# A change to a kernel

A Trainium2 kernel in raw Bass. Each change is traced through the code before it is run; then its result is given, and at the end why.

## The inputs

From the reference program:

~~~python
kernel_name = 'mk_seq_postln_d2_jaxref_r8_9fad40'
~~~

The reference program's inputs, by name, type and shape:

~~~text
L0_attn_x: float32 [32, 256, 128]
L0_attn_Wq: float32 [128, 128]
L0_attn_Wk: float32 [128, 128]
L0_attn_Wv: float32 [128, 128]
L0_attn_Wp: float32 [128, 128]
L0_attn_bp: float32 [128]
L0_attn_rel_embed: float32 [256, 128]
L0_ffn_router_w: float32 [128, 14]
L0_ffn_rms_w: float32 [14, 128]
L0_ffn_w1: float32 [14, 128, 256]
L0_ffn_w2: float32 [14, 256, 128]
L0_ffn_rms_w_s: float32 [2, 128]
L0_ffn_w1_s: float32 [2, 128, 256]
L0_ffn_w2_s: float32 [2, 256, 128]
L1_attn_ln1_g: float32 [128]
L1_attn_ln1_b: float32 [128]
L1_attn_Wk: float32 [128, 128]
L1_attn_Wv: float32 [128, 128]
L1_attn_Wr: float32 [128, 128]
L1_attn_Wo: float32 [128, 128]
L1_attn_time_decay: float32 [128]
L1_attn_time_first: float32 [128]
L1_attn_mix_k: float32 [128]
L1_attn_mix_v: float32 [128]
L1_attn_mix_r: float32 [128]
L1_attn_ln2_g: float32 [128]
L1_attn_ln2_b: float32 [128]
L1_attn_Wfk: float32 [128, 512]
L1_attn_Wfv: float32 [512, 128]
L1_attn_Wfr: float32 [128, 128]
L1_ffn_ln1_w: float32 [128]
L1_ffn_ln1_b: float32 [128]
L1_ffn_in_proj_w: float32 [384, 128]
L1_ffn_in_proj_b: float32 [384]
L1_ffn_out_proj_w: float32 [128, 128]
L1_ffn_out_proj_b: float32 [128]
L1_ffn_ln2_w: float32 [128]
L1_ffn_ln2_b: float32 [128]
L1_ffn_router_w: float32 [8, 128]
L1_ffn_w1: float32 [8, 128, 256]
L1_ffn_w2: float32 [8, 256, 128]
~~~

## The kernel

This version passes the check below. Parts that the changes do not touch are left out, as marked.

~~~python
from contextlib import ExitStack
import concourse.bass as bass
from concourse import mybir
ALU = mybir.AluOpType
ACT = mybir.ActivationFunctionType
AX = mybir.AxisListType
F32 = mybir.dt.float32
BF16 = mybir.dt.bfloat16
I32 = mybir.dt.int32
P = 128
B, T, D = 32, 256, 128
TOK = B * T
BLK = T // P
NPG = P // B
NT = TOK // P
NH, HD = 16, 8
W = P + T
QUAD = 4
# ... lines 19 to 25 left out
    def sb(name, shape, dt=F32):
        return ctx.enter_context(nc.sbuf_tensor(f"{tag}_{name}", shape, dt))
# ... lines 28 to 30 left out
    def sem(name):
        handle = ctx.enter_context(nc.semaphore(f"{tag}_{name}"))
        numbers.append(handle.num)
        return handle
# ... lines 35 to 49 left out
class Core:
    def __init__(self, nc, ctx, a):
        self.nc, self.a = nc, a
        sb = lambda name, shape, dt=F32: ctx.enter_context(nc.sbuf_tensor(name, shape, dt))
        dr = lambda name, shape, dt=F32: nc.dram_tensor(name, shape, dt, kind="Internal").ap()
        self.ident = sb("ident", [P, P])
        self.neg_half = sb("neg_half", [P, 2])
        self.rows = sb("rows", [P, NT, D])
        self.moments = sb("row_moments", [P, NT, 2])
        self.qk_heads = dr("qk_heads", [B, D, 2 * T])
        self.tokens = dr("tokens", [TOK, D])
# ... lines 61 to 66 stand in the diff
        self.gates_out = ctx.enter_context(nc.semaphore("moe1_gates_out"))
        self.indirect = {phase: [ctx.enter_context(nc.semaphore(f"{phase}{u}")) for u in range(n)]
                         for phase, n in (("moe0_taken", TAKEN), ("moe0_gathered", 4),
                                          ("moe1_taken", FETCHED), ("moe1_scattered", HELD))}
        self.shear = dr("shear", [NQ, P, QUAD * W + P])
def setup(nc, c):
    with ExitStack() as ctx:
        sb, psum, sem = scope(nc, ctx, "setup")
# ... lines 75 to 78 left out
        def _(pool):
# ... lines 80 to 82 left out
            nc.gpsimd.affine_select(out=c.ident[:, :], in_=c.ident[:, :], compare_op=ALU.not_equal,
                                    fill=1.0, base=0, pattern=[[-1, P]], channel_multiplier=1)
# ... lines 85 to 94 left out
class Heads:
    SLOTS, AHEAD, RAWS, MV, STORES = 3, 9, 3, 32, 4
    def __init__(self, nc, ctx):
        sb, psum, sem = scope(nc, ctx, "heads")
        self.values = sb("values", [P, NT, NH, HD + 1])
# ... lines 100 to 107 left out
        self.qk_in = [sem(f"qk_in{s}") for s in range(self.SLOTS)]
# ... lines 109 to 112 left out
def load_heads(sp, c, heads, t, slot):
    rows = c.qk_heads[t]
    for g in range(QUAD):
        sp.dma_start(heads.qk[32 * g:32 * g + HD, slot, :, 1:], of_group(rows, g)).then_inc(heads.qk_in[slot], 16)
# ... lines 117 to 123 left out
def mask_future(nc, pool, heads, no, ring):
    pool.wait_ge(heads.rel_moved, 2 * no + 2)
    for b in range(BLK):
        future = heads.raw[:, ring, :, b * P + 1:(b + 1) * P]
        m = nc.gpsimd.affine_select(out=future, in_=future, compare_op=ALU.is_ge, fill=-BIG, base=1 - P,
                                    pattern=[[0, QUAD], [1, P - 1]], channel_multiplier=1)
    m.then_inc(heads.masked, 1)
def project_heads(nc, c, heads):
    a = c.a
    PART = heads.STORES
    values, qk, stored = heads.values, heads.qk_out, heads.stored
    with ExitStack() as ctx:
        sb, psum, sem = scope(nc, ctx, "project")
        wq, wk, wv = (sb(n, [P, D]) for n in ("w_query", "w_key", "w_value"))
        xt = [sb(f"xt{u}", [P, PART * T]) for u in range(2)]
        qk_bank, v_bank = ([psum(f"{n}{u}") for u in range(2)] for n in ("qk_bank", "v_bank"))
        weights_in, x_in = sem("weights_in"), [sem(f"x_in{u}") for u in range(2)]
        qk_made, v_made, qk_out, v_out = (sem(n) for n in ("qk_made", "v_made", "qk_out", "v_out"))
# ... lines 142 to 149 left out
        def _(sp):
            for u in range(2):
                sp.dma_start(xt[u][:, :], a["x_t"][:, u * PART * T:(u + 1) * PART * T]).then_inc(x_in[u], 16)
# ... lines 153 to 155 left out
            def store(i, u, more):
# ... lines 157 to 170 left out
                if more:
                    sp.wait_ge(v_made, PART * (2 * i + u + 1))
                    sp.dma_start(xt[u][:, :], a["x_t"][:, bass.ds((2 * i + u + 2) * PART * T, PART * T)]).then_inc(x_in[u], 16)
# ... lines 174 to 182 left out
        def _(pe):
# ... lines 184 to 197 left out
            for i in range(PARTS // 2):
                for u in range(2):
                    pe.wait_ge(x_in[u], 16 * i + 16)
                    for j in range(PART):
# ... lines 202 to 205 left out
                        wait_past(pe, v_out, t - 1)
# ... lines 207 to 211 left out
                        mm.then_inc(v_made, 1)
# ... lines 213 to 215 left out
        def _(act):
# ... lines 217 to 224 left out
            for g in range(QUAD):
                rows, at = of_group(a["rel_t"], g), slice(32 * g, 32 * g + HD)
                act.dma_start(heads.e[at, :, 1:P], rows[:, :, P + 1:T]).then_inc(e_in, 16)
                act.dma_start(heads.e[at, :, P + 1:W], rows[:, :, 1:T]).then_inc(e_in, 16)
            for i in range(PARTS // 2):
                for u in range(2):
                    for j in range(PART):
# ... lines 232 to 234 left out
                        nc.scalar.copy(qk[j][:, :], qk_bank[j % 2][:, :]).then_inc(qk_out, 1)
# ... lines 236 to 255 left out
def wait_past(eng, sem, value):
    if not isinstance(value, int) or value > 0:
        eng.wait_ge(sem, value)
def attend_relative(nc, c, heads_in):
    a = c.a
    values, qk_st, e_st = heads_in.values, heads_in.qk, heads_in.e
# ... lines 262 to 264 left out
    SLOTS, AHEAD, RAWS, MV = heads_in.SLOTS, heads_in.AHEAD, heads_in.RAWS, heads_in.MV
    LAG, RING = 4, 8
    STEPS = NH // 2
# ... lines 268 to 271 left out
    FOLD = NQ // 2
    with ExitStack() as ctx:
        sb, psum, sem = scope(nc, ctx, "attend")
        wp, bias = sb("w_out", [P, D]), sb("b_out", [P, D])
        score, prob_t = (sb(n, [P, RING, W]) for n in ("score", "prob_t"))
# ... lines 277 to 284 left out
        s_bank, t_bank, o_bank = [psum(f"score_bank{j}") for j in range(3)], [psum(f"turn_bank{j}") for j in range(2)], psum("out_bank")
        consts_in, x_in = sem("consts_in"), sem("x_in")
        qk_made, summed, first_centred, centred, turned, exped, pv_done = (
            sem(n) for n in ("qk_made", "summed", "first_centred", "centred", "turned", "exped", "pv_done"))
        extra_made, drained, v_ready, outs_ready, recip_done, biased = (
# ... lines 290 to 340 left out
        def _(pe):
# ... lines 342 to 366 left out
            def bank_free(t, what):
                at = order.index(what)
# ... lines 369 to 392 left out
            def extra(t, what):
# ... lines 394 to 406 left out
                else:
                    half = int(what[-1])
# ... lines 409 to 413 left out
            def mix(t, s, v):
                quad = (s // 2 - 2) % NQ
                at = t - (s < 4)
                pe.wait_ge(exped, NH * at + QUAD * (quad + 1))
                if quad == 0:
                    pe.wait_ge(v_ready, at + 1)
                if quad % 2 == 0:
                    wait_past(pe, outs_ready, 2 * at + quad // 2)
                now = v_now[(v - (s < 4)) % 3]
                lo = quad % 2 * T
                for g in range(QUAD):
                    m = QUAD * quad + g
                    nc.tensor.matmul(o_bank[MV * g:MV * (g + 1), lo:lo + T], now[:, 0, m, :], prob_t[:, m % RING, 0:T],
                                     start=True, stop=False)
                for g in range(QUAD):
                    m = QUAD * quad + g
                    mm = nc.tensor.matmul(o_bank[MV * g:MV * (g + 1), lo + P:lo + T], now[:, 1, m, :], prob_t[:, m % RING, T:W],
                                          start=False, stop=True)
                mm.then_inc(pv_done, 1)
            def batch(t):
                v = t % 3
                first, last = t == 0, t == B
# ... lines 436 to 456 left out
        def _(act):
# ... lines 458 to 475 left out
            def batch(t):
                first, last = t == 0, t == B
# ... lines 478 to 624 left out
TOPK = 2
# ... lines 626 to 629 left out
GRP = 4
GROUPS, TAKEN, LOADED = 2, 8, 4
# ... lines 632 to 638 left out
FETCHED, HELD = 16, 24
# ... lines 640 to 648 left out
def along(ap, k):
    return ap.unsqueeze(1).broadcast_to([ap.shape[0], k, ap.shape[1]])
# ... lines 651 to 656 left out
        sb = lambda what, shape, dt=F32: ctx.enter_context(nc.sbuf_tensor(f"{name}_{what}", shape, dt))
# ... lines 658 to 664 left out
        sb = lambda what, shape, dt=F32: ctx.enter_context(nc.sbuf_tensor(f"{self.name}_{what}", shape, dt))
# ... lines 666 to 675 left out
        sb = lambda what, shape, dt=F32: ctx.enter_context(nc.sbuf_tensor(f"pair_{what}", shape, dt))
        self.take, self.put = sb("take", [P, PAIR_STEPS], I32), sb("put", [P, PAIR_STEPS], I32)
# ... lines 678 to 681 left out
        sb = lambda what, shape: ctx.enter_context(nc.sbuf_tensor(f"shared_{what}", shape, F32))
        sem = lambda what: kept.enter_context(nc.semaphore(f"shared_{what}"))
# ... lines 684 to 687 left out
        self.weights_in, self.scaled, self.made, self.ready, self.acc_done, self.acc_out, self.added = (
            sem(x) for x in ("weights_in", "scaled", "made", "ready", "acc_done", "acc_out", "added"))
# ... lines 690 to 724 left out
        rows = self.c.rows[:, BLK * t:BLK * (t + 1), :].rearrange("p j d -> p (j d)")
# ... lines 726 to 729 left out
        sb, psum, sem = scope(nc, ctx, f"{ex.name}_gate")
# ... lines 731 to 735 left out
    PART = 16
    with ExitStack() as ctx:
        sb, psum, sem = scope(nc, ctx, f"{ex.name}_score")
# ... lines 739 to 905 left out
def choose_experts(nc, c, ex, logit, shared):
# ... lines 907 to 912 left out
    with ExitStack() as ctx:
        sb, psum, sem = scope(nc, ctx, f"{ex.name}_choose")
        earlier_f, earlier, every = sb("earlier_f", [P, P]), sb("earlier", [P, P], BF16), sb("every", [P, P], BF16)
# ... lines 916 to 932 left out
        half = NT // 2
        PART = 4
        COLS, S = PART * TOPK, ex.group_steps
# ... lines 936 to 945 left out
        filled, made, vector_did, exped, ranked = sem("filled"), sem("made"), sem("vector_did"), sem("exped"), sem("ranked")
# ... lines 947 to 1139 left out
def route(nc, c, ex, shared):
    a = c.a
    S, CH, RING, DEEP = ex.group_steps, 4, 8, 3
    STEPS = GROUPS * S
    CHUNKS = -(-STEPS // CH)
    LISTED = NT // GROUPS * TOPK
    with ExitStack() as ctx:
        sb, psum, sem = scope(nc, ctx, f"{ex.name}_route")
# ... lines 1148 to 1304 left out
def choose_pairs(nc, c, ex, pairs, logit, groups):
    n, S = ex.n, PAIR_STEPS
    COLS = 8
# ... lines 1308 to 1317 left out
    with ExitStack() as ctx:
        sb, psum, sem = scope(nc, ctx, "pairs")
# ... lines 1320 to 1348 left out
        filled, made, vector_did, exped = sem("filled"), sem("made"), sem("vector_did"), sem("exped")
        counted, copied, ranked, totalled = sem("counted"), sem("copied"), sem("ranked"), sem("totalled")
# ... lines 1351 to 1354 left out
        def _(pool):
# ... lines 1356 to 1359 left out
            nc.gpsimd.affine_select(out=back_f[:, :], in_=back_f[:, :], compare_op=ALU.is_ge, fill=0.0,
                                    base=0, pattern=[[-1, P]], channel_multiplier=1).then_inc(made, 1)
# ... lines 1362 to 1407 left out
        def _(dve):
# ... lines 1409 to 1513 left out
            for k in range(PARTS):
# ... lines 1515 to 1517 left out
                for j in range(COLS):
                    col = k * COLS + j
# ... lines 1520 to 1551 left out
def route_pairs(nc, c, ex, pairs, out):
    S, BATCH, RING, DEEP, LEAD, LAG = PAIR_STEPS, 8, 12, 3, 14, 10
# ... lines 1554 to 1556 left out
    with ExitStack() as ctx:
        sb, psum, sem = scope(nc, ctx, "duo")
# ... lines 1559 to 1577 left out
        def _(pool):
            pool.wait_ge(c.tokens_out[ex.name], 16 * 4 * NPG)
            pool.wait_ge(c.gates_out, 16 * 4 * NPG)
            def gather(s):
                wait_past(pool, turned, s - FETCHED + 1)
                wait_past(pool, added, s - FETCHED + 1)
                nc.gpsimd.indirect_dma_start(rows_sb[:, s % FETCHED, :], None, c.pair_rows,
                                             bass.IndirectOffsetOnAxis(pairs.take[:, s:s + 1], 0)).then_inc(fetched[s % FETCHED], 16)
# ... lines 1586 to 1606 left out
        def _(pe):
# ... lines 1608 to 1635 left out
            for s in range(S):
# ... lines 1637 to 1642 left out
                at = 2 * s % LOADED
                output(s, experts[at:at + 2])
        @block.scalar
        def _(act):
            def rows_transposed(s):
                act.wait_ge(turned, s + 1)
                wait_past(act, hid_made, s - DEEP + 1)
                nc.scalar.copy(rows_t[s % DEEP][:, :], turn_bank[s % 2][:, 0:P]).then_inc(rows_ready, 1)
# ... lines 1651 to 1679 left out
        def _(dve):
# ... lines 1681 to 1693 left out
            def spread(s):
                dve.wait_ge(added, s + 1)
                wait_past(dve, moments_done, s)
                nc.vector.bn_stats(stats[:, :], total[:, s % HELD, :]).then_inc(stats_done, 1)
# ... lines 1698 to 1704 left out
            def keep(s):
# ... lines 1706 to 1708 left out
                at = s % HELD
# ... lines 1710 to 1712 left out
            for s in range(S + LAG):
# ... lines 1714 to 1717 left out
                if s < S:
                    spread(s)
# ... lines 1720 to 1723 left out
class BatchConstants:
    HB, LOADS = 4, 16 * 6
    def __init__(self, nc, ctx):
        self.nc = nc
# ... lines 1728 to 1734 stand in the diff
        sp.dma_start(self.w_in[:, :], a["in_proj_t"]).then_inc(self.loaded, 16)
        sp.dma_start(self.b_in[:, :], a["in_proj_b"]).then_inc(self.loaded, 16)
        sp.dma_start(self.w_out[:, :], a["out_proj_t"]).then_inc(self.loaded, 16)
        sp.dma_start(self.out_bias[:, :], a["out_proj_b"].broadcast_to([P, D])).then_inc(self.loaded, 16)
        load_columns(sp, a, ("attn1_ln_w", "attn1_ln_b"), self.cols, self.loaded)
    def masks(self, pool):
        self.nc.gpsimd.memset(self.of_a[:, :], 1.0).then_inc(self.made, 1)
        pool.wait_ge(self.made, 1)
        self.nc.gpsimd.affine_select(out=self.of_a[:, :], in_=self.of_a[:, :], compare_op=ALU.is_ge, fill=0.0, base=0,
                                pattern=[[-P // self.HB, self.HB]], channel_multiplier=1).then_inc(self.made, 1)
        pool.wait_ge(self.made, 2)
        self.nc.gpsimd.affine_select(out=self.of_a[:, :], in_=self.of_a[:, :], compare_op=ALU.is_ge, fill=0.0, base=P // self.HB - 1,
                                pattern=[[P // self.HB, self.HB]], channel_multiplier=-1).then_inc(self.made, 1)
        work = self.of_head[:, :, :]
        self.nc.gpsimd.memset(work, 1.0).then_inc(self.made, 1)
        pool.wait_ge(self.made, 4)
        self.nc.gpsimd.affine_select(out=work, in_=work, compare_op=ALU.is_ge, fill=0.0, base=0,
                                pattern=[[-self.HB * HD, self.HB], [-HD, self.HB]], channel_multiplier=1).then_inc(self.made, 1)
# ... lines 1753 to 1768 stand in the diff
                                        channel_multiplier=1)
        s.then_inc(self.made, 1)
def recur(nc, c, choice, groups, fixed):
# ... lines 1772 to 1775 left out
    with ExitStack() as ctx:
        sb, psum, sem = scope(nc, ctx, "recur")
        raw, w_now, w_old = (sb(x, [P, 3, D]) for x in ("w_raw", "w_now", "w_old"))
        w_out, w_r = sb("w_out", [P, D]), sb("w_r", [P, D])
# ... lines 1780 to 1785 left out
        e_k, half_tanh, gated, both = ([sb(f"{x}{u}", [P, T]) for u in range(2)] for x in ("e_k", "half_tanh", "gated", "both"))
# ... lines 1787 to 1800 left out
        z_ready, turned, xn_ready, made, exped, tanhed, o_made = (
            sem(x) for x in ("z_ready", "turned", "xn_ready", "made", "exped", "tanhed", "o_made"))
# ... lines 1803 to 1805 left out
        z2_ready, turned2, yn_ready, both_ready, r2_made, k_made, rectified, squared, tanhed2, v_made, gated2_done, totalled, kept = (
# ... lines 1807 to 1822 left out
        def _(sp):
# ... lines 1824 to 1826 left out
            sp.dma_start(w_out[:, :], a["rwkv_wo"]).then_inc(loaded, 16)
# ... lines 1828 to 1830 left out
            def regroup(t):
                sp.wait_ge(stored[t % DEEP], 16 * (t // DEEP + 1))
                sp.dma_start(groups[t::B, :, 0:D + 1], c.x3[t].rearrange("(g n) d -> n g d", n=NPG)).then_inc(regrouped, 16)
# ... lines 1834 to 1844 left out
        def _(pe):
# ... lines 1846 to 1852 left out
            def project(t):
                u = t % 2
                pe.wait_ge(xn_ready, t + 1)
                wait_past(pe, exped, t - 1)
# ... lines 1857 to 1863 left out
            def output(t):
# ... lines 1865 to 1871 left out
                mm.then_inc(o_made, 1)
# ... lines 1873 to 1895 left out
            def values(t):
# ... lines 1897 to 1903 left out
                mm.then_inc(v_made, 1)
# ... lines 1905 to 1920 left out
        def _(act):
# ... lines 1922 to 1941 left out
            def normalise_row(t):
                rows = c.rows[:, BLK * t:BLK * (t + 1), :]
# ... lines 1944 to 2010 left out
        def _(dve):
# ... lines 2012 to 2016 left out
            def first_sum(t):
                dve.wait_ge(gathered[t % GOT], 16 * BLK * TOPK * (t // GOT + 1))
                wait_past(dve, summed, t)
                for j in range(BLK):
                    at = BLK * t + j
# ... lines 2022 to 2025 left out
            def second_sum(t):
                dve.wait_ge(half_summed, t + 1)
                for j in range(BLK):
                    at = BLK * t + j
# ... lines 2030 to 2033 left out
            def spread(k, t, src):
                for j in range(BLK):
                    s = nc.vector.bn_stats(stats[k][:, j, :], src[:, j, :])
                s.then_inc(stats_done[k], 1)
# ... lines 2038 to 2058 left out
            def weigh(t):
                dve.wait_ge(exped, t + 1)
# ... lines 2061 to 2072 left out
            def add_output(t):
                dve.wait_ge(o_made, t + 1)
# ... lines 2075 to 2088 left out
            def gate(t):
                dve.wait_ge(tanhed, t + 1)
                dve.wait_ge(ratio_done, t + 1)
                wait_past(dve, o_made, t - 1)
                nc.vector.scalar_tensor_tensor(out=gated[t % 2][:, :], in0=half_tanh[t % 2][:, :], scalar=1.0, in1=ratio[:, :],
                                               op0=ALU.add, op1=ALU.mult).then_inc(gated_done, 1)
            def gate_second(t):
                dve.wait_ge(tanhed2, t + 1)
                dve.wait_ge(v_made, t + 1)
                wait_past(dve, totalled, t)
                nc.vector.scalar_tensor_tensor(out=gated2[:, :], in0=half_tanh2[:, :], scalar=1.0, in1=out_bank[:, T:T + BLK * D],
                                               op0=ALU.add, op1=ALU.mult).then_inc(gated2_done, 1)
            def add_second(t):
# ... lines 2102 to 2104 left out
                nc.vector.tensor_tensor(sums, sums, gated2[:, :], ALU.add).then_inc(totalled, 1)
# ... lines 2106 to 2115 left out
            nc.vector.tensor_scalar(w_out[:, :], w_out[:, :], 0.5, None, ALU.mult).then_inc(folded, 1)
# ... lines 2117 to 2119 left out
            nc.vector.tensor_copy(decay_row[:, :], keep[:, 0:1].broadcast_to([P, T])).then_inc(folded, 1)
            dve.wait_ge(folded, 4)
            for i in turns:
# ... lines 2123 to 2161 left out
                if live(i - 5):
                    dve.wait_ge(totalled, i - 4)
                    spread(2, i - 5, total[(i - 5) % SUMS])
        @block.gpsimd
        def _(pool):
            def gather(t, m):
                if m == 0:
                    wait_past(pool, summed, t - GOT + 1)
                at = BLK * TOPK * t + m
                nc.gpsimd.indirect_dma_start(got[t % GOT][:, m, :], None, c.expert_out[0:choice.slot_rows, :],
                                             bass.IndirectOffsetOnAxis(choice.slots[:, at:at + 1], 0)).then_inc(gathered[t % GOT], 16)
# ... lines 2173 to 2204 left out
            fixed.masks(pool)
def attend_batches(nc, c, groups, fixed, ex, logit, scale, bias):
    a = c.a
    HB = fixed.HB
    SLOTS = 4
    STEPS = NT // SLOTS
    C = SLOTS * P
    soft = Count("peak", "centred")
# ... lines 2213 to 2234 stand in the diff
        turn_bank, q_bank, k_bank, v_bank, s_bank, p_bank, o_bank, x_bank = (
            psum(x) for x in ("turn_bank", "q_bank", "k_bank", "v_bank", "s_bank", "p_bank", "o_bank", "x_bank"))
        folded = sem("folded")
        n, PART = ex.n, 16
# ... lines 2239 to 2241 left out
        zt, shifted, minus_half = sb("zt", [P, C]), sb("shifted", [P, SLOTS]), sb("minus_half", [P, SLOTS])
        router_in, experts_in, halves_set, aggregated, eps_added, rooted, rows_normed = (
            sem(x) for x in ("router_in", "experts_in", "halves_set", "aggregated", "eps_added", "rooted", "rows_normed"))
        rows_turned, rows_moved, scored, logits_kept, router_ready, bias_kept = (
            sem(x) for x in ("rows_turned", "rows_moved", "scored", "logits_kept", "router_ready", "bias_kept"))
# ... lines 2247 to 2257 stand in the diff
        loads = fixed.LOADS
        @block.sync
        def _(sp):
# ... lines 2261 to 2275 stand in the diff
            def root(q):
                cols = slice(SLOTS * q, SLOTS * (q + 1))
                pool.wait_ge(aggregated, q + 1)
                nc.gpsimd.tensor_scalar(shifted[:, :], c.moments[:, cols, 1], LN_EPS, None, ALU.add).then_inc(eps_added, 1)
                pool.wait_ge(eps_added, q + 1)
                nc.gpsimd.tensor_tensor(ex.rstd[:, cols], shifted[:, :], minus_half[:, :], ALU.pow).then_inc(rooted, 1)
            def normalise_rows(q, half):
                pool.wait_ge(rooted, q + 1)
                for j in range(2 * half, 2 * half + 2):
                    at = SLOTS * q + j
                    m = nc.gpsimd.tensor_scalar(ex.z[:, at, :], c.rows[:, at, :], c.moments[:, at, 0:1], ex.rstd[:, at:at + 1],
                                                ALU.subtract, ALU.mult)
                if half:
                    m.then_inc(rows_normed, 1)
                    cols = slice(SLOTS * q, SLOTS * (q + 1))
                    nc.gpsimd.tensor_tensor(groups[:, cols, 0:D], groups[:, cols, 0:D], c.rows[:, cols, :], ALU.add)
            def scale_expert(e):
                pool.wait_ge(bias_kept, 1)
                nc.gpsimd.tensor_scalar(ex.w1[:, e, 0:H2], ex.w1[:, e, 0:H2], factor[:, e * per:e * per + 1], None, ALU.mult)
            def normalise_probs(g, u):
# ... lines 2296 to 2315 stand in the diff
                        root(f - 2)
# ... lines 2317 to 2323 stand in the diff
                step(2 * i + 2, 0)
            step(STEPS - 1, 1, last=True)
# ... lines 2326 to 2329 left out
        def positions(ap, s):
            return ap[:, s * P:(s + 1) * P]
        @block.tensor
        def _(pe):
# ... lines 2334 to 2337 left out
            def turn_rows(q):
                pe.wait_ge(rows_normed, q + 1)
                pe.wait_ge(hn_ready, min(q + 5, STEPS))
# ... lines 2341 to 2354 left out
            def bias_of_experts():
                pe.wait_ge(experts_in, 48)
                pe.wait_ge(router_in, 48)
                for e in range(n):
                    for k in range(2):
                        at = hidden_in.start + 2 * e + k
# ... lines 2361 to 2368 left out
            def project(f, v):
                pe.wait_ge(hn_ready, f + 1)
                pe.wait_ge(q_ready, f)
                nc.tensor.matmul(q_bank[:, :], w_in[:, 0:D], hn[v][:, :], start=True, stop=True).then_inc(q_made, 1)
                wait_past(pe, k_ready, 2 * f)
                nc.tensor.matmul(k_bank[:, :], w_in[:, D:2 * D], hn[v][:, :], start=True, stop=True).then_inc(k_made, 1)
            def scores(g, s, v):
                pe.wait_ge(softened, soft.before(g))
                nc.tensor.matmul(s_bank[:, :], ident_bf[:, :], causal[:, :], start=True, stop=False)
                for n in range(NPG):
# ... lines 2379 to 2390 stand in the diff
                pe.wait_ge(p_out, g)
                flat_p = prob[u][:, :, :].rearrange("p h s -> p (h s)")
# ... lines 2393 to 2403 stand in the diff
                pe.wait_ge(o_out, g + 1)
                pe.wait_ge(x_out, g)
                if g == FOLD_AT:
                    fold_router()
                if g == EXPERTS_AT:
# ... lines 2409 to 2417 stand in the diff
                    g = SLOTS * f + s
                    back = not first or s >= 2
                    if back:
                        turn_probs(g - 2, s % 2)
# ... lines 2422 to 2443 stand in the diff
                step(2 * i + 2, 0)
            step(STEPS - 1, 1, last=True)
# ... lines 2446 to 2452 stand in the diff
                if q > STEPS - 3:
                    turn_rows(q)
# ... lines 2455 to 2458 left out
        def _(act):
            act.wait_ge(loaded, loads)
            act.wait_ge(folded, 3)
            def affine(f, v):
                act.wait_ge(turned, f + 1)
                nc.scalar.activation(hn[v][:, :], turn_bank[:, :], ACT.Identity, bias=cols[:, 1:2], scale=cols[:, 0:1]
                                     ).then_inc(hn_ready, 1)
            def place_queries(f, v):
                act.wait_ge(q_made, f + 1)
                for b in range(HB):
                    e = nc.scalar.activation(q_blocks[v][:, :, b, :], q_bank[:, :].rearrange("p (n s) -> p n s", s=B),
                                             ACT.Identity, bias=q_shift[:, b:b + 1], scale=of_b[:, b:b + 1])
                e.then_inc(q_ready, 1)
            def probs_out(g):
                act.wait_ge(p_turned, g + 1)
                act.wait_ge(o_made, g)
                nc.scalar.copy(prob_t[:, :], p_bank[:, :]).then_inc(p_out, 1)
            def exponents(g, u):
                act.wait_ge(softened, soft(g, "centred"))
                nc.scalar.activation(e_x[u][:, :, :], centred[u][:, :, :], ACT.Exp, scale=SM_SCALE).then_inc(exped, 1)
# ... lines 2479 to 2486 stand in the diff
                nc.scalar.copy(zt[:, :], turn_bank[:, :]).then_inc(rows_moved, 1)
            def step(f, v, first=False, last=False):
                for s in range(SLOTS):
                    g = SLOTS * f + s
                    back = not first or s >= 2
                    if back:
                        probs_out(g - 2)
                        act.wait_ge(normed, g - 1)
                    exponents(g, s % 2)
                    if not last:
                        if s == 0:
# ... lines 2498 to 2509 stand in the diff
                step(2 * i + 2, 0)
            step(STEPS - 1, 1, last=True)
# ... lines 2512 to 2514 left out
                outputs_out(NT - 2 + s)
            for q in (STEPS - 2, STEPS - 1):
# ... lines 2517 to 2531 stand in the diff
            def prepare(f):
                for s in range(SLOTS):
                    at = SLOTS * f + s
                    m = nc.vector.tensor_scalar(z[:, s, :], groups[:, at, 0:D], groups[:, at, D:D + 1], None, ALU.mult)
                m.then_inc(z_ready, 1)
            def place_keys(f, v, half):
                dve.wait_ge(k_made, f + 1)
                for h in range(HB // 2 * half, HB // 2 * (half + 1)):
                    m = nc.vector.tensor_scalar(k_blocks[v][:, :, h, :], k_bank[:, :].rearrange("p (n s) -> p n s", s=B),
                                                of_a[:, h:h + 1], k_shift[:, h:h + 1], ALU.mult, ALU.add)
                m.then_inc(k_ready, 1)
            def sums(g, u):
                dve.wait_ge(exped, g + 1)
                nc.vector.tensor_reduce(total[:, :], e_x[u][:, :, :], AX.X, ALU.add).then_inc(totalled, 1)
                dve.wait_ge(totalled, g + 1)
                nc.vector.reciprocal(recip[u][:, :], total[:, :]).then_inc(recip_done, 1)
            def soften(g, u):
                dve.wait_ge(s_made, g + 1)
                s_view = s_bank[:, :].rearrange("p (h s) -> p h s", s=B)
# ... lines 2551 to 2561 stand in the diff
                                        along(router_bias[:, :], SLOTS), ALU.add).then_inc(logits_kept, 1)
            def add(g):
                dve.wait_ge(x_made, g + 1)
                if g == FOLD_AT:
                    dve.wait_ge(router_in, 48)
                    nc.vector.tensor_copy(router_bias[:, :], x_bank[:, fold_in])
                    nc.vector.tensor_scalar(router_now[:, :], router[:, :], factor[:, 0:1], None, ALU.mult).then_inc(router_ready, 1)
                if g == EXPERTS_AT:
                    dve.wait_ge(experts_in, 48)
                    nc.vector.tensor_copy(ex.w1[:, :, H2:], x_bank[:, hidden_in].rearrange("p (e k) -> p e k", k=2)
# ... lines 2572 to 2577 left out
                nc.vector.tensor_tensor(fresh[:, :], x_bank[:, 0:D], row_bias[:, :], ALU.add).then_inc(x_out, 1)
                dve.wait_ge(x_out, g + 1)
                nc.vector.tensor_tensor(c.rows[:, g, :], groups[:, g, 0:D], fresh[:, :], ALU.add).then_inc(rows_done, 1)
            def spread(g):
                dve.wait_ge(rows_done, g + 1)
                nc.vector.bn_stats(stats[g % 4][:, :], c.rows[:, g, :]).then_inc(stats_done, 1)
            def aggregate(g):
                dve.wait_ge(stats_done, g + 1)
                m = nc.vector.bn_aggr(c.moments[:, g, :], stats[g % 4][:, :])
                if g % SLOTS == SLOTS - 1:
                    m.then_inc(aggregated, 1)
            def step(f, v, first=False, last=False):
                for s in range(SLOTS):
                    g = SLOTS * f + s
                    if not first or s >= 1:
                        sums(g - 1, (s - 1) % 2)
                    if not first:
                        if g >= 5:
# ... lines 2596 to 2602 stand in the diff
                            prepare(f + 2)
                        if s >= 2:
                            place_keys(f + 1, 1 - v, s - 2)
# ... lines 2606 to 2610 left out
            for half in range(2):
# ... lines 2612 to 2627 left out
def build(nc, a, out):
    with ExitStack() as ctx:
# ... lines 2630 to 2643 left out
        fixed = BatchConstants(nc, ctx)
        recur(nc, c, choice0, groups, fixed)
        with ExitStack() as second:
            ex = Experts(nc, second, "moe1", 8, a["w1_1"], a["w2_1"])
            logit = second.enter_context(nc.sbuf_tensor("moe1_logit", [P, NT, ex.n], F32))
            attend_batches(nc, c, groups, fixed, ex, logit, a["ln2_w"], a["ln2_b"])
# ... lines 2650 to 2652 left out
def kernel(**inputs):
    import numpy as _np
    import concourse.bacc as _bacc
    from concourse import mybir as _mybir
    from concourse.bass_utils import run_bass_kernel_spmd as _run
# ... lines 2658 to 2663 stand in the diff
        "wp_t": take("L0_attn_Wp").T, "bp": take("L0_attn_bp")[None], "rel_t": take("L0_attn_rel_embed").T,
        "router0": take("L0_ffn_router_w"), "rms_w_t": take("L0_ffn_rms_w").T, "w1_0": take("L0_ffn_w1"),
        "w2_0": take("L0_ffn_w2"), "rms_w_s_t": take("L0_ffn_rms_w_s").T, "w1_s": take("L0_ffn_w1_s"),
        "w2_s": take("L0_ffn_w2_s"),
        "rwkv_ln1_g": column("L1_attn_ln1_g"), "rwkv_ln1_b": column("L1_attn_ln1_b"),
        "rwkv_wk": take("L1_attn_Wk"), "rwkv_wv": take("L1_attn_Wv"), "rwkv_wr": take("L1_attn_Wr"),
        "rwkv_wo": take("L1_attn_Wo"), "time_decay": column("L1_attn_time_decay"),
        "time_first": column("L1_attn_time_first"), "mix_k": column("L1_attn_mix_k"),
        "mix_v": column("L1_attn_mix_v"), "mix_r": column("L1_attn_mix_r"),
# ... lines 2673 to 2680 stand in the diff
    arrays = {f"in_{name}": _np.ascontiguousarray(x) for name, x in laid_out.items()}
    a = {name: nc.dram_tensor(f"in_{name}", x.shape, _mybir.dt.from_np(x.dtype), kind="ExternalInput").ap()
# ... lines 2683 to 2687 left out
~~~

## The check

Each version is built for the chip and then run in the instruction-level simulator with its race detector on. The run must end, and the outputs must be finite and agree with the reference within bounds. A version can fail by a data race, a semaphore race, a deadlock, NaN or inf, wrong values, a read of memory that it has not written, or a refusal by the build. The simulator fills memory that was never written with NaN and refuses most reads of bytes that still belong to an earlier tile.

## Change 1, to the kernel above

~~~diff
--- before.py
+++ after.py
@@ -61,6 +61,7 @@
         self.pair_rows = dr("pair_rows", [TOK, ROW])
         self.expert_out = dr("expert_out", [SLOT_TILES * P, D])
         self.x3 = dr("x3", [B, T, D + 1])
+        self.values = dr("batch_values", [2, P, 4, D])
         self.vector_passed, self.pool_passed, self.sync_passed = (
             ctx.enter_context(nc.semaphore(x)) for x in ("vector_passed", "pool_passed", "sync_passed"))
         self.tokens_out = {name: ctx.enter_context(nc.semaphore(f"{name}_tokens_out")) for name in ("moe0", "moe1")}
@@ -1728,7 +1729,7 @@
         sb, psum, sem = scope(nc, ctx, "fixed")
         self.w_in, self.w_out = sb("w_in", [P, 3 * D]), sb("w_out", [P, D])
         self.b_in, self.cols, self.out_bias = sb("b_in", [P, 3]), sb("cols", [P, 2]), sb("out_bias", [P, D])
-        self.of_a, self.column_a = sb("of_a", [P, self.HB]), sb("column_a", [P, NH, HD])
+        self.of_a = sb("of_a", [P, self.HB])
         self.causal_f, self.of_head = sb("causal_f", [P, NPG * P]), sb("of_head", [P, self.HB, self.HB])
         self.loaded, self.made = sem("loaded"), sem("made")
     def load(self, sp, a):
@@ -1753,16 +1754,8 @@
         pool.wait_ge(self.made, 5)
         self.nc.gpsimd.affine_select(out=work, in_=work, compare_op=ALU.is_ge, fill=0.0, base=HD - 1,
                                 pattern=[[self.HB * HD, self.HB], [HD, self.HB]], channel_multiplier=-1).then_inc(self.made, 1)
-        self.nc.gpsimd.memset(self.column_a[:, :, :], 1.0).then_inc(self.made, 1)
+        self.nc.gpsimd.memset(self.causal_f[:, :], 0.0).then_inc(self.made, 1)
         pool.wait_ge(self.made, 7)
-        col = self.column_a[:, :, :].rearrange("p (x y) d -> p x (y d)", x=self.HB)
-        self.nc.gpsimd.affine_select(out=col, in_=col, compare_op=ALU.is_ge, fill=0.0, base=0,
-                                pattern=[[-P // self.HB, self.HB], [0, P // self.HB]], channel_multiplier=1).then_inc(self.made, 1)
-        pool.wait_ge(self.made, 8)
-        self.nc.gpsimd.affine_select(out=col, in_=col, compare_op=ALU.is_ge, fill=0.0, base=P // self.HB - 1,
-                                pattern=[[P // self.HB, self.HB], [0, P // self.HB]], channel_multiplier=-1).then_inc(self.made, 1)
-        self.nc.gpsimd.memset(self.causal_f[:, :], 0.0).then_inc(self.made, 1)
-        pool.wait_ge(self.made, 10)
         for b in range(self.HB):
             s = self.nc.gpsimd.affine_select(out=self.causal_f[b * B:(b + 1) * B, :], in_=self.causal_f[b * B:(b + 1) * B, :],
                                         compare_op=ALU.is_ge, fill=-BIG, base=0, pattern=[[0, NPG * self.HB], [-1, B]],
@@ -2213,22 +2206,23 @@
     with ExitStack() as ctx:
         sb, psum, sem = scope(nc, ctx, "batch")
         w_in, w_out, b_in, cols, out_bias = fixed.w_in, fixed.w_out, fixed.b_in, fixed.cols, fixed.out_bias
-        of_a, column_a, causal_f, of_head = fixed.of_a, fixed.column_a, fixed.causal_f, fixed.of_head
+        of_a, causal_f, of_head = fixed.of_a, fixed.causal_f, fixed.of_head
         loaded, made = fixed.loaded, fixed.made
-        w_out_b = sb("w_out_b", [P, HB, D])
         row_bias, of_b = sb("row_bias", [P, D]), sb("of_b", [P, HB])
         q_shift, k_shift = sb("q_shift", [P, HB]), sb("k_shift", [P, HB])
         causal = sb("causal", [P, NPG * P], BF16)
         ident_bf = sb("ident_bf", [P, P], BF16)
         z = sb("z", [P, SLOTS, D])
         hn = [sb(f"hn{v}", [P, C]) for v in range(2)]
-        q_blocks, k_blocks, hn_blocks = ([sb(f"{x}{v}", [P, SLOTS * NPG, HB, B]) for v in range(2)]
-                                         for x in ("q_blocks", "k_blocks", "hn_blocks"))
-        v_blocks = [sb(f"v_blocks{s}", [P, NPG, D]) for s in range(SLOTS)]
+        q_blocks, k_blocks = ([sb(f"{x}{v}", [P, SLOTS * NPG, HB, B]) for v in range(2)]
+                                         for x in ("q_blocks", "k_blocks"))
+        v_rows = sb("v_rows", [P, SLOTS, D])
+        v_blocks = [sb(f"v_blocks{v}", [P, SLOTS * NPG, D]) for v in range(2)]
+        v_near = sb("v_near", [P, SLOTS * NPG, P // HB])
         centred, e_x, prob = ([sb(f"{x}{u}", [P, NPG * HB, B]) for u in range(2)] for x in ("centred", "e_x", "prob"))
         peak, total = sb("peak", [P, NPG * HB]), sb("total", [P, NPG * HB])
         recip = [sb(f"recip_{u}", [P, NPG * HB]) for u in range(2)]
-        prob_t, out_t = sb("prob_t", [P, NPG * P]), sb("out_t", [P, HB, NPG, B])
+        prob_t, out_t = sb("prob_t", [P, NPG * P]), sb("out_t", [P, NPG, B])
         fresh = sb("fresh", [P, D])
         stats = [sb(f"stats{u}", [P, 6]) for u in range(4)]
         stats_done = sem("stats_done")
@@ -2247,11 +2241,11 @@
         FOLD_AT, EXPERTS_AT = 1, 6 * SLOTS + 1
         score_of = lambda g: g // SLOTS - 3 if g % SLOTS == 0 and g // SLOTS >= 3 else None
         logits_in, hidden_in, fold_in = slice(D, D + SLOTS * n), slice(D + SLOTS * n, D + SLOTS * n + 2 * n), slice(3 * D, 3 * D + n)
-        hn_spread = sem("hn_spread")
+        v_out, v_stored, v_in, v_placed = (sem(x) for x in ("v_out", "v_stored", "v_in", "v_placed"))
         z_ready, turned, hn_ready, q_made, k_made, q_ready, k_ready = (
             sem(x) for x in ("z_ready", "turned", "hn_ready", "q_made", "k_made", "q_ready", "k_ready"))
-        s_made, v_made, v_ready, softened, exped, totalled, recip_done, normed = (
-            sem(x) for x in ("s_made", "v_made", "v_ready", "softened", "exped", "totalled", "recip_done", "normed"))
+        s_made, v_made, softened, exped, totalled, recip_done, normed = (
+            sem(x) for x in ("s_made", "v_made", "softened", "exped", "totalled", "recip_done", "normed"))
         p_turned, p_out, o_made, o_out, x_made, x_out, rows_done = (
             sem(x) for x in ("p_turned", "p_out", "o_made", "o_out", "x_made", "x_out", "rows_done"))
         block = ctx.enter_context(nc.Block())
@@ -2261,15 +2255,32 @@
             sp.dma_start(router[:, :], a["router1_t"]).then_inc(router_in, 16)
             sp.dma_start(factor[:, :], scale).then_inc(router_in, 16)
             sp.dma_start(shift[:, :], bias).then_inc(router_in, 16)
+            def spread_values(f):
+                v = f % 2
+                sp.wait_ge(v_out, f + 1)
+                sp.dma_start(c.values[v], v_rows[:, :, :]).then_inc(v_stored, 16)
+                sp.wait_ge(v_stored, 16 * (f + 1))
+                wait_past(sp, v_placed, 2 * f)
+                rows = c.values[v].rearrange("(n s) g d -> s g n d", n=NPG)
+                for x in range(HB):
+                    at, wide = slice(B * x, B * (x + 1)), slice(P // HB * x, P // HB * (x + 1))
+                    sp.dma_start(v_near[at, :, :].rearrange("p (g n) d -> p g n d", g=SLOTS), rows[:, :, :, wide]
+                                 ).then_inc(v_in, 16)
+            spread_values(0)
             sp.dma_start(ex.w1[:, :, 0:H2], ex.w1_dram.rearrange("e c h -> c e h")).then_inc(experts_in, 16)
             for k in range(2):
                 sp.dma_start(ex.w2[:, :, k * D:(k + 1) * D], ex.w2_dram[:, k * P:(k + 1) * P, :].rearrange("e p d -> p e d")
                              ).then_inc(experts_in, 16)
-            for k in range(NT // PART):
+            def send_rows(k):
                 sp.wait_ge(rows_normed, (k + 1) * PART // SLOTS)
                 for m in range(NPG):
                     sp.dma_start(in_output_order(c.pair_rows, m)[:, k * PART:(k + 1) * PART, 0:D],
                                  ex.z[m * B:(m + 1) * B, k * PART:(k + 1) * PART, :]).then_inc(c.tokens_out[ex.name], 16)
+            for f in range(1, STEPS):
+                spread_values(f)
+                if f % SLOTS == SLOTS - 1 and f > SLOTS:
+                    send_rows(f // SLOTS - 1)
+            send_rows(STEPS // SLOTS - 1)
         @block.gpsimd
         def _(pool):
             nc.gpsimd.memset(minus_half[:, :], -0.5).then_inc(halves_set, 1)
@@ -2296,20 +2307,24 @@
                 pool.wait_ge(recip_done, g + 1)
                 nc.gpsimd.tensor_tensor(prob[u][:, :, :], e_x[u][:, :, :], bcast(recip[u][:, :], B), ALU.mult
                                         ).then_inc(normed, 1)
-            def spread(f, v):
-                pool.wait_ge(hn_ready, f + 1)
-                pool.sem_inc(c.pool_passed, 1)
-                pool.wait_ge(made, 11)
-                rows = hn[v][:, :].rearrange("p (n s) -> p n s", s=B).unsqueeze(2).broadcast_to([P, SLOTS * NPG, HB, B])
-                nc.gpsimd.tensor_copy(hn_blocks[v][:, :, :, :], rows).then_inc(hn_spread, 1)
+            def place_values(f, half):
+                v = f % 2
+                pool.wait_ge(v_in, 16 * HB * (f + 1))
+                wait_past(pool, o_made, SLOTS * (f - 1))
+                at = slice(SLOTS * NPG // 2 * half, SLOTS * NPG // 2 * (half + 1))
+                wide = [P, SLOTS * NPG // 2 * HB, HB, HD]
+                near = v_near[:, at, :].rearrange("p g (b c) -> p (g b) c", c=HD).unsqueeze(2).broadcast_to(wide)
+                of_block = of_a[:, :].unsqueeze(1).unsqueeze(3).broadcast_to(wide)
+                nc.gpsimd.tensor_tensor(v_blocks[v][:, at, :].rearrange("p g (b a c) -> p (g b) a c", a=HB, b=HB), near, of_block,
+                                        ALU.mult).then_inc(v_placed, 1)
             def step(f, v, first=False, last=False):
                 for s in range(SLOTS):
                     g = SLOTS * f + s
                     if not first or s >= 2:
                         pool.wait_ge(p_turned, g - 1)
                     normalise_probs(g, s % 2)
-                    if s == 1 and not last:
-                        spread(f + 1, 1 - v)
+                    if s < 2:
+                        place_values(f, s)
                     if s == 0 and 8 <= f < 8 + n:
                         scale_expert(f - 8)
                     if s == 2 and f >= 2:
@@ -2317,7 +2332,7 @@
                         normalise_rows(f - 2, 0)
                     if s == 3 and f >= 2:
                         normalise_rows(f - 2, 1)
-            spread(0, 0)
+            pool.wait_ge(made, 8)
             step(0, 0, first=True)
             for i in range((STEPS - 2) // 2):
                 step(2 * i + 1, 1)
@@ -2379,12 +2394,10 @@
                     q, k = (x[v][:, s * NPG + n, :, :].rearrange("p h s -> p (h s)") for x in (q_blocks, k_blocks))
                     mm = nc.tensor.matmul(s_bank[:, n * P:(n + 1) * P], q, k, start=False, stop=n == NPG - 1)
                 mm.then_inc(s_made, 1)
-            def value(g, s, v):
-                pe.wait_ge(v_ready, g)
-                for n in range(NPG):
-                    rows = hn_blocks[v][:, s * NPG + n, :, :].rearrange("p h s -> p (h s)")
-                    mm = nc.tensor.matmul(v_bank[:, n * D:(n + 1) * D], rows, w_in[:, 2 * D:],
-                                          start=True, stop=True)
+            def value(f, v):
+                wait_past(pe, v_out, f)
+                for s in range(SLOTS):
+                    mm = nc.tensor.matmul(v_bank[:, s * D:(s + 1) * D], positions(hn[v], s), w_in[:, 2 * D:], start=True, stop=True)
                 mm.then_inc(v_made, 1)
             def turn_probs(g, u):
                 pe.wait_ge(normed, g + 1)
@@ -2393,11 +2406,13 @@
                 for n in range(NPG):
                     mm = nc.tensor.transpose(p_bank[:, n * P:(n + 1) * P], flat_p[:, n * P:(n + 1) * P], c.ident[:, :])
                 mm.then_inc(p_turned, 1)
-            def mix(g, s):
+            def mix(g):
+                f, s = g // SLOTS, g % SLOTS
                 pe.wait_ge(p_out, g + 1)
                 pe.wait_ge(o_out, g)
+                pe.wait_ge(v_placed, 2 * f + 2)
                 for n in range(NPG):
-                    mm = nc.tensor.matmul(o_bank[:, n * P:(n + 1) * P], v_blocks[s][:, n, :], prob_t[:, n * P:(n + 1) * P],
+                    mm = nc.tensor.matmul(o_bank[:, n * P:(n + 1) * P], v_blocks[f % 2][:, s * NPG + n, :], prob_t[:, n * P:(n + 1) * P],
                                           start=True, stop=True)
                 mm.then_inc(o_made, 1)
             def output(g):
@@ -2409,9 +2424,7 @@
                     bias_of_experts()
                 if score_of(g) is not None:
                     score(score_of(g))
-                for b in range(HB):
-                    mm = nc.tensor.matmul(x_bank[:, 0:D], out_t[:, b, :, :].rearrange("p n s -> p (n s)"), w_out_b[:, b, :],
-                                          start=b == 0, stop=b == HB - 1)
+                mm = nc.tensor.matmul(x_bank[:, 0:D], out_t[:, :, :].rearrange("p n s -> p (n s)"), w_out[:, :], start=True, stop=True)
                 mm.then_inc(x_made, 1)
             def step(f, v, first=False, last=False):
                 for s in range(SLOTS):
@@ -2422,22 +2435,22 @@
                     if s == 0:
                         pe.wait_ge(q_ready, f + 1)
                         pe.wait_ge(k_ready, 2 * f + 2)
-                        pe.wait_ge(hn_spread, f + 1)
                     scores(g, s, v)
-                    value(g, s, v)
                     if not last:
                         if s == 0:
                             turn(f + 1)
                         if s == 1:
                             project(f + 1, 1 - v)
+                            value(f + 1, 1 - v)
                     if s == 2 and f >= 3:
                         turn_rows(f - 3)
                     if back:
-                        mix(g - 2, (s - 2) % SLOTS)
+                        mix(g - 2)
                     if not first or s >= 3:
                         output(g - 3)
             turn(0)
             project(0, 0)
+            value(0, 0)
             step(0, 0, first=True)
             for i in range((STEPS - 2) // 2):
                 step(2 * i + 1, 1)
@@ -2446,7 +2459,7 @@
             turn_rows(STEPS - 3)
             for s in range(2):
                 turn_probs(NT - 2 + s, s)
-                mix(NT - 2 + s, SLOTS - 2 + s)
+                mix(NT - 2 + s)
                 output(NT - 3 + s)
             output(NT - 1)
             for q in range(STEPS - 3, STEPS):
@@ -2479,8 +2492,14 @@
             def outputs_out(g):
                 act.wait_ge(o_made, g + 1)
                 act.wait_ge(x_made, g)
-                nc.scalar.copy(out_t[:, :, :, :], o_bank[:, :].rearrange("p (n h s) -> p h n s", n=NPG, h=HB)
-                               ).then_inc(o_out, 1)
+                for b in range(HB):
+                    at = slice(P // HB * b, P // HB * (b + 1))
+                    x = nc.scalar.copy(out_t[at, :, :], o_bank[at, :].rearrange("p (n h s) -> p n h s", n=NPG, h=HB)[:, :, b, :])
+                x.then_inc(o_out, 1)
+            def values_out(f):
+                act.wait_ge(v_made, f + 1)
+                wait_past(act, v_stored, 16 * f)
+                nc.scalar.copy(v_rows[:, :, :].rearrange("p g d -> p (g d)"), v_bank[:, :]).then_inc(v_out, 1)
             def move_rows(q):
                 act.wait_ge(rows_turned, q + 1)
                 wait_past(act, scored, q)
@@ -2498,12 +2517,14 @@
                             affine(f + 1, 1 - v)
                         if s == 1:
                             place_queries(f + 1, 1 - v)
+                            values_out(f + 1)
                     if back:
                         outputs_out(g - 2)
                     if s == 2 and f >= 3:
                         move_rows(f - 3)
             affine(0, 0)
             place_queries(0, 0)
+            values_out(0)
             step(0, 0, first=True)
             for i in range((STEPS - 2) // 2):
                 step(2 * i + 1, 1)
@@ -2517,15 +2538,13 @@
                 move_rows(q)
         @block.vector
         def _(dve):
-            dve.wait_ge(made, 11)
+            dve.wait_ge(made, 8)
             nc.vector.tensor_reduce(of_b[:, :], of_head[:, :, :].rearrange("p x y -> p y x"), AX.X, ALU.add).then_inc(folded, 1)
             nc.vector.tensor_copy(causal[:, :], causal_f[:, :])
             nc.vector.tensor_copy(ident_bf[:, :], c.ident[:, :])
             dve.wait_ge(loaded, loads)
             dve.wait_ge(folded, 2)
             nc.vector.tensor_tensor(row_bias[:, :], x_bank[:, 0:D], out_bias[:, :], ALU.add)
-            for b in range(HB):
-                nc.vector.tensor_scalar(w_out_b[:, b, :], w_out[:, :], of_b[:, b:b + 1], None, ALU.mult)
             nc.vector.tensor_scalar(q_shift[:, :], of_b[:, :], b_in[:, 0:1], None, ALU.mult).then_inc(folded, 1)
             nc.vector.tensor_scalar(k_shift[:, :], of_a[:, :], b_in[:, 1:2], None, ALU.mult).then_inc(folded, 1)
             dve.wait_ge(folded, 4)
@@ -2551,11 +2570,6 @@
                 nc.vector.tensor_reduce(peak[:, :], s_view, AX.X, ALU.max).then_inc(softened, 1)
                 dve.wait_ge(softened, soft(g, "peak"))
                 nc.vector.tensor_tensor(centred[u][:, :, :], s_view, bcast(peak[:, :], B), ALU.subtract).then_inc(softened, 1)
-            def place_values(g, s):
-                dve.wait_ge(v_made, g + 1)
-                nc.vector.tensor_tensor(v_blocks[s][:, :, :], v_bank[:, :].rearrange("p (n d) -> p n d", d=D),
-                                        along(column_a[:, :, :].rearrange("p h d -> p (h d)"), NPG), ALU.mult
-                                        ).then_inc(v_ready, 1)
             def keep_logits(q):
                 dve.wait_ge(scored, q + 1)
                 nc.vector.tensor_tensor(logit[:, SLOTS * q:SLOTS * (q + 1), :], x_bank[:, logits_in].rearrange("p (j e) -> p j e", e=n),
@@ -2596,7 +2610,6 @@
                             aggregate(g - 5)
                         spread(g - 4)
                     soften(g, s % 2)
-                    place_values(g, s)
                     if not last:
                         if s == 1 and f + 2 < STEPS:
                             dve.wait_ge(turned, f + 2)
@@ -2658,6 +2671,9 @@
     nc = _bacc.Bacc("TRN2", target_bir_lowering=False, num_devices=1)
     take = lambda name: _np.asarray(inputs[name])
     column = lambda name: take(name)[:, None]
+    def by_second_digit(rows):
+        values = rows[2].reshape(4, 4, HD).swapaxes(0, 1).reshape(D)
+        return _np.stack([rows[0], rows[1], values], axis=1)
     laid_out = {
         "x": take("L0_attn_x"), "x_t": take("L0_attn_x").reshape(TOK, D).T,
         "wq_t": take("L0_attn_Wq").T, "wk_t": take("L0_attn_Wk").T, "wv_t": take("L0_attn_Wv").T,
@@ -2673,8 +2689,8 @@
         "rwkv_ln2_g": column("L1_attn_ln2_g"), "rwkv_ln2_b": column("L1_attn_ln2_b"),
         "rwkv_wfk": take("L1_attn_Wfk"), "rwkv_wfv": take("L1_attn_Wfv"), "rwkv_wfr": take("L1_attn_Wfr"),
         "attn1_ln_w": column("L1_ffn_ln1_w"), "attn1_ln_b": column("L1_ffn_ln1_b"),
-        "in_proj_t": take("L1_ffn_in_proj_w").T, "in_proj_b": take("L1_ffn_in_proj_b").reshape(3, D).T,
-        "out_proj_t": take("L1_ffn_out_proj_w").T, "out_proj_b": take("L1_ffn_out_proj_b")[None],
+        "in_proj_t": take("L1_ffn_in_proj_w").T, "in_proj_b": by_second_digit(take("L1_ffn_in_proj_b").reshape(3, D)),
+        "out_proj_t": take("L1_ffn_out_proj_w").T.reshape(4, 4, HD, D).swapaxes(0, 1).reshape(D, D), "out_proj_b": take("L1_ffn_out_proj_b")[None],
         "ln2_w": column("L1_ffn_ln2_w"), "ln2_b": column("L1_ffn_ln2_b"), "router1_t": take("L1_ffn_router_w").T,
         "w1_1": take("L1_ffn_w1"), "w2_1": take("L1_ffn_w2"),
     }
~~~

### Trace

1. The hunks in order.
   - `Core`: new DRAM `batch_values` [2,128,4,128].
   - `BatchConstants`: `column_a` and its memset and two selects go; `made` ends at a new count.
   - `attend_batches` buffers: `w_out_b` and `hn_blocks` go; `v_rows`, `v_near` and two 16-tile `v_blocks` come in; `out_t` shrinks to [P,4,32].
   - Semaphores: `hn_spread` and `v_ready` go; `v_out, v_stored, v_in, v_placed` come in.
   - Sync: `spread_values` and a reordered `send_rows`.
   - Pool: `spread` is replaced by `place_values`; the `pool_passed` increment goes.
   - PE: `value` runs once per f, `mix` takes new operands, `output` is one matmul.
   - Scalar: `outputs_out` becomes four copies; `values_out` is new.
   - Vector: `place_values` and the `w_out_b` loop go.
   - Host: the value bias and the rows of `out_proj_t` are permuted.

2. `made` count. `of_a` gives 1, 2, 3; the `of_head` memset gives 4; its selects give 5 and 6; the `causal_f` memset gives 7. `wait_ge(self.made, 7)` covers exactly these, and the last select gives 8. Pool and vector both wait for 8, so `of_a` is complete before `place_values` reads it.

3. Does the new layout compute the same sum? Probabilities after the turn have partition (a, sk) and columns (n, b, sq), where head = 4a + b, since `of_a` marks partition block a. Load x puts value columns 32x..32x+31 of row (n s) at partition 32x+s, tile 4g+n. That is block a=x with columns (b c). `place_values` writes columns (b a c) as near[(b c)] times `of_a[p,a]`. `o_bank` therefore has rows (b a c). `outputs_out` takes partitions 32b..32b+31 and column block h=b, the only block belonging to that head digit. Host `out_proj_t` reshaped (4,4,HD,D) with axes 0 and 1 swapped has rows (b,a,c). The value bias gets the same order, and `in_proj_t` stays natural, as the loads need. The values match.

4. Shapes. `near`: [P,8,32] becomes [P,32,8], broadcast to [P,32,4,8]; `wide` = [P, 4*4//2*4=32, 4, 8]. The `of_a` view [P,1,4,1] broadcasts to that, and the output view of 8 tiles by 128 is [P,32,4,8]. All are SBUF, which Pool may access. The load's source is [32,4,4,32], and the destination view is `p g n d` of 16 by 32, also [32,4,4,32]. The partition is in dim 0 and the last dim is contiguous. Is a four-dimensional DRAM source accepted by the builder? The Trainium skill does not say, so this remains a risk rather than a finding. Each scalar copy is [32,4,32] on both sides, starting at 0, 32, 64 or 96.

5. `v_bank`. `value` writes four 128-column fp32 slices, 2048 bytes, one bank. Each slice is a single start/stop matmul over disjoint columns, so cleared bits harm nothing. `wait_past(pe, v_out, f)` holds value(f) until the copy of f-1; for f=0 it drops out. `values_out(f)` waits `v_made` f+1. PE and scalar never share the bank at once.

6. `v_rows` and DRAM. `values_out(f)` waits `v_stored` 16f, so store f-1 has landed. Sync waits 16(f+1) before loading back, which is the full increment required between dependent DMAs. Store f overwrites `values[f%2]`, last read by loads f-2. Sync passed `v_placed` 2(f-1) during spread f-1, and pool counted those after `v_in` 64(f-1). At f=2 that is 2 placings, after `v_in` 64. At f=15 it is 28, after 896. The order holds.

7. `v_near` is single. Loads f wait `v_placed` 2f: for f=1 this is both halves of 0. Could `v_in` be met by mixed loads? All four of f-1 are complete before any of f is issued, so no.

8. `v_blocks[f%2]`. `place_values` waits `o_made` 4(f-1); the last old reader is mix(4f-5), which makes the count 4f-4. Equal. `mix(g)` waits `v_placed` 2f+2, both halves. At f=15 that is 32, the total of pool increments.

9. Removed pool wait on `hn_ready`: who still guards `hn[v]`? Its readers are project and value on PE. `affine(f)` waits `turned` f+1; turn(f) is issued at step f-1, after value(f-2) at step f-3, and matmuls complete in program order. The rewrite cannot overtake value.

10. Removed vector waits. `centred[u]` at g was read by exponents(g-2); `sums(g-1)` in front of soften waits `exped` g. `recip[u]` rewritten by sums(g-1) was read by normalise(g-3); exponents(g-1) waited `normed` g-2. Both are still ordered without `v_made`.

11. Deadlock, start: value(0,0) follows project(0,0) and `values_out(0)` follows `place_queries(0,0)`. Sync then stores and loads; pool step 0 places both halves at s=0,1; PE first mixes at s=2. Does half 1 need that mix? It needs normalise_probs(1), hence `recip_done` 2. Vector does sums(1) at g=2, from exponents(1) and scores(1). PE issued scores at s=1, and none of these wait on mix(0). No cycle.

12. Middle, f=7: mix(28) at s=2 needs `v_placed` 16. Pool's second half follows `p_turned` 28, which PE's turn_probs(27) gives at s=1. Values 7 were made at step 6, s=1. At step 7, `values_out(8)` waits `v_stored` 128, store 7; sync got there after `v_placed` 12, pool step 5. Free.

13. Sync ordering. `send_rows` runs after f=7, 11, 15 and once more: k=0,1,2,3, the same four. Waits are `rows_normed` 4, 8, 12, 16. Count 8 comes from pool step 9; spread_values(11) already needed `v_placed` 22 from step 10. Count 12 comes from step 13, count 16 from the tail. Experts' loads now follow spread_values(0), but their first use is g=25 and pool f=8.

14. `outputs_out`: the increment sits on the fourth copy, and ScalarE's queue is strict FIFO. `x_made` g guards `out_t` against output(g-1), and the next mix waits `o_out`. `output` reads `w_out` directly, already an operand of this phase; PE's opening waits at lines 2334 to 2337 are left out.

15. Was `pool_passed` awaited? No printed line waits on it; the unprinted ones cannot settle it. Space: removed 512+2048+16384+8192+1536 = 28672 bytes per partition, added 2048+16384+2048 = 20480. It shrinks. Semaphores grow by two, and their total cannot be formed.

16. No printed line yields a fault. The riskiest new access is the reload of `v_near` through DRAM; `sp.wait_ge(v_stored, 16 * (f + 1))` and `wait_past(sp, v_placed, 2 * f)` close it. What remains is a builder limit on the four-dimensional load or a hidden wait on `pool_passed`. The forecast is a pass.

Verdict before the run: it passes the check (chance of passing: 77 in 100).

### Result

The version passed the check. It also gave the right result on a Trainium2 chip.

## Why change 1 passed

A near version failed with a data race:

~~~text
RaceCondition: Serialization hazard (Pool instruction with Q7 core 2 reading SBUF partitions 32-47 then Pool instruction with Q7 core 0 reading SBUF partitions 32-47): the earlier instruction is Pool instruction #922 and engine Pool is only synchronized with Pool instructions through #921 when the current instruction issues; two Q7 cores both reading, or both writing, the same 16 SBUF partitions at the same time can corrupt data and hang the Pool engine (seen on trn2 hardware). Make the Pool engine wait for the earlier instruction's completion before it issues the current one.
Earlier instruction:
[cut]
~~~

From that version to this one (the hunks that bear on the fault; 5 others are left out):

~~~diff
--- before.py
+++ after.py
@@ -2314,8 +2312,10 @@
                 pool.wait_ge(v_in, 16 * HB * (f + 1))
                 wait_past(pool, o_made, SLOTS * (f - 1))
-                for x in range(2 * half, 2 * half + 2):
-                    at = slice(B * x, B * (x + 1))
-                    nc.gpsimd.tensor_copy(v_blocks[v][at, :, :].rearrange("p g (b a c) -> p g b a c", a=HB, b=HB)[:, :, :, x, :],
-                                          v_near[at, :, :].rearrange("p g (b c) -> p g b c", b=HB)).then_inc(v_placed, 1)
+                at = slice(SLOTS * NPG // 2 * half, SLOTS * NPG // 2 * (half + 1))
+                wide = [P, SLOTS * NPG // 2 * HB, HB, HD]
+                near = v_near[:, at, :].rearrange("p g (b c) -> p (g b) c", c=HD).unsqueeze(2).broadcast_to(wide)
+                of_block = of_a[:, :].unsqueeze(1).unsqueeze(3).broadcast_to(wide)
+                nc.gpsimd.tensor_tensor(v_blocks[v][:, at, :].rearrange("p g (b a c) -> p (g b) a c", a=HB, b=HB), near, of_block,
+                                        ALU.mult).then_inc(v_placed, 1)
             def step(f, v, first=False, last=False):
                 for s in range(SLOTS):
~~~

The easiest place to break was the Pool write into `v_blocks`. The passing version does it with full-width instructions: `nc.gpsimd.tensor_tensor(v_blocks[v][:, at, :]...` reads `v_near` and `of_a` from partition 0 over all 128, and `of_a` zeroes the foreign blocks. Its cores therefore keep the same 16 partitions as in the other full-width Pool instructions, such as `normalise_probs` just ahead.

The near version looped `for x in range(2 * half, 2 * half + 2)` over `at = slice(B * x, B * (x + 1))`. For x = 1 the copy starts at partition 32, so core 0 reads 32-47, which core 2 reads in an instruction starting at 0. That is the pair in the message. Instruction #922 is likely the `tensor_tensor` of `normalise_probs`; the Pool queue does not wait on its `normed` before the copy.

The deciding rule, two cores both reading, or both writing, the same 16 partitions without a wait, comes from the message. A skill page adds that consecutive Pool instructions are no barrier between cores.

The round trip through DRAM is held by `sp.wait_ge(v_stored, 16 * (f + 1))`, and the reuse of `v_near` by `wait_past(sp, v_placed, 2 * f)`.

The trace in hindsight. Steps 6 to 8 carry the pass: store before reload, one `v_near` in use, and both halves placed before `mix`. Their counts recompute: 28 placings after `v_in` 896, `o_made` 4f-4, `v_placed` 32. Step 15's bytes also hold, 28672 removed and 20480 added.

The gap is that no step asks which Q7 core serves which partitions. Step 4 checks only shapes and memory for the Pool operands, and step 16 calls the reload of `v_near` the riskiest access, while the near version failed at the Pool instruction's start partition.

The result settles step 4's doubt about the four-dimensional load and step 15's about an unprinted wait on `pool_passed`. Step 14 left PE's opening waits unseen; the run found no race there.

To carry over. When a change adds Pool compute on a partition slice, work out core by core, from each operand's start partition, which 16 partitions are read and which are written, and look for a Pool wait, or an explicit drain, behind earlier instructions in which another core also reads, or also writes, the same ones. A full-width masked instruction starting at 0 keeps the mapping of its full-width neighbours.
